# Rescheduled expert feed-forward interleave in a fused cross-attention and mixture-of-experts block, with extra PSUM banks and a separate drain for the last batch

A Trainium2 kernel in raw Bass, reviewed for correctness before it was run.

## The reference

~~~python
import numpy as np
import jax
import jax.numpy as jnp
def _softmax(x, axis=-1):
    return jax.nn.softmax(x, axis=axis)
def _gelu(x):
    return jax.nn.gelu(x, approximate=True)
def _silu(x):
    return jax.nn.silu(x)
def _sigmoid(x):
    return jax.nn.sigmoid(x)
def _layernorm(x, axis=-1, eps=1e-05):
    m = jnp.mean(x, axis=axis, keepdims=True)
    v = jnp.var(x, axis=axis, keepdims=True)
    return (x - m) / jnp.sqrt(v + eps)
def _scatter_add(tgt, idx, src, axis=0):
    return tgt.at[idx].add(src)
def _segment_sum(src, seg, n):
    return jax.ops.segment_sum(src, seg, n)
kernel_name = 'mk_flamingo_gated_d1_seqx_r8_d2055e'
def setup_inputs(seed: int=0):
    np.random.seed(seed)
    _w = jnp.asarray
    def _rec_inputs():
        import jax
        import jax.numpy as jnp
        _rk = jax.random.key(seed)
        x = -0.0002928 + 1 * jax.random.normal(jax.random.fold_in(_rk, 1), (4, 256, 128), jnp.float32)
        _lenS = 256 - jax.random.randint(jax.random.fold_in(_rk, 7), (4,), 0, max(1, 256 // 4) + 1, jnp.int32)
        _lenS2 = 1601 - jax.random.randint(jax.random.fold_in(_rk, 8), (4,), 0, max(1, 1601 // 4) + 1, jnp.int32)
        _ctx_1024P = jax.random.normal(jax.random.fold_in(_rk, 11), (4, 16, 128), jnp.float32)
        _ctx_1024c = jax.random.dirichlet(jax.random.fold_in(_rk, 511), 0.3 * jnp.ones((16,), jnp.float32), (4, 1601))
        _ctx_1024t = jnp.einsum('bsk,bkd->bsd', _ctx_1024c, _ctx_1024P)
        _ctx_1024t = _ctx_1024t * jax.lax.rsqrt(jnp.mean(jnp.square(_ctx_1024t)) + 1e-12) * 0.953939
        ctx_1024 = -1.39393e-06 + 0.999914 * (_ctx_1024t + 0.3 * jax.random.normal(jax.random.fold_in(_rk, 611), (4, 1601, 128), jnp.float32))
        _validS = jnp.arange(256)[None, :] < _lenS[:, None]
        _validS2 = jnp.arange(1601)[None, :] < _lenS2[:, None]
        _causal = jnp.tril(jnp.ones((256, 256), dtype=bool))
        mask_1x1xSxS2_if1 = jnp.where(jnp.ones((1, 1, 256, 1601), dtype=bool), 1, 0).astype(jnp.int32)
        _g = jax.random.normal(jax.random.fold_in(_rk, 9001), (2, 1), jnp.float32)
        _g = jnp.sign(_g) * jnp.maximum(jnp.abs(_g), 1.0) + (_g == 0) * 1.0
        g_xattn = _g[0]
        g_ffn = _g[1]
        return (x, ctx_1024, mask_1x1xSxS2_if1, g_xattn, g_ffn)
    x, ctx_1024, mask_1x1xSxS2_if1, g_xattn, g_ffn = _rec_inputs()
    def _L0_xattn_setup():
        import jax, jax.numpy as jnp
        import numpy as np
        import math
        H = 16
        D_MODEL = 128
        B, S = (2, 256)
        key = jax.random.key(seed)
        ks = jax.random.split(key, 7)
        q = jax.random.normal(ks[0], (B, S, D_MODEL), dtype=jnp.float32)
        k = jax.random.normal(ks[1], (B, S, D_MODEL), dtype=jnp.float32)
        v = jax.random.normal(ks[2], (B, S, D_MODEL), dtype=jnp.float32)
        mask = jnp.ones((1, 1, S, S), dtype=jnp.int32)
        sc = 1.0 / math.sqrt(D_MODEL)
        W_Q = jax.random.normal(ks[3], (D_MODEL, D_MODEL), dtype=jnp.float32) * sc
        W_K = jax.random.normal(ks[4], (D_MODEL, D_MODEL), dtype=jnp.float32) * sc
        W_V = jax.random.normal(ks[5], (D_MODEL, D_MODEL), dtype=jnp.float32) * sc
        W_T = jax.random.normal(ks[6], (D_MODEL, D_MODEL), dtype=jnp.float32) * sc
        return {'q': q, 'k': k, 'v': v, 'mask': mask, 'W_Q': W_Q, 'W_K': W_K, 'W_V': W_V, 'W_T': W_T}
    _L0_xattn_all = _L0_xattn_setup()
    _L0_xattn_in = {k: v for k, v in _L0_xattn_all.items() if k in ('W_Q', 'W_K', 'W_V', 'W_T')}
    del _L0_xattn_all
    def _L0_ffn_setup():
        import jax, jax.numpy as jnp
        import numpy as np
        HIDDEN = 128
        INTER = 256
        NUM_EXPERTS = 8
        TOPK = 2
        STD = 0.02
        key = jax.random.key(seed)
        k1, k2, k3, k4 = jax.random.split(key, 4)
        return {'hidden_states': jax.random.normal(k1, (1, 256, HIDDEN), dtype=jnp.float32), 'w1': jax.random.normal(k2, (NUM_EXPERTS, 2 * INTER, HIDDEN), dtype=jnp.float32) * STD, 'w2': jax.random.normal(k3, (NUM_EXPERTS, HIDDEN, INTER), dtype=jnp.float32) * STD, 'router_w': jax.random.normal(k4, (NUM_EXPERTS, HIDDEN), dtype=jnp.float32) * STD}
    _L0_ffn_all = _L0_ffn_setup()
    _L0_ffn_in = {k: v for k, v in _L0_ffn_all.items() if k in ('w1', 'w2', 'router_w')}
    del _L0_ffn_all
    return {'x': x, 'ctx_1024': ctx_1024, 'mask_1x1xSxS2_if1': mask_1x1xSxS2_if1, 'g_xattn': g_xattn, 'g_ffn': g_ffn, 'L0_xattn_W_Q': _L0_xattn_in['W_Q'], 'L0_xattn_W_K': _L0_xattn_in['W_K'], 'L0_xattn_W_V': _L0_xattn_in['W_V'], 'L0_xattn_W_T': _L0_xattn_in['W_T'], 'L0_ffn_w1': _L0_ffn_in['w1'], 'L0_ffn_w2': _L0_ffn_in['w2'], 'L0_ffn_router_w': _L0_ffn_in['router_w']}
def reference(x, ctx_1024, mask_1x1xSxS2_if1, g_xattn, g_ffn, L0_xattn_W_Q, L0_xattn_W_K, L0_xattn_W_V, L0_xattn_W_T, L0_ffn_w1, L0_ffn_w2, L0_ffn_router_w):
    import jax
    import jax.numpy as jnp
    def _L0_xattn_ref(q, k, v, mask, W_Q, W_K, W_V, W_T):
        import jax, jax.numpy as jnp
        import numpy as np
        import math
        H = 16
        D_MODEL = 128
        B, S = (2, 256)
        def split_heads(x):
            Bq, Sq, Dq = x.shape
            return x.reshape(Bq, Sq, H, Dq // H).transpose(0, 2, 1, 3)
        Q = split_heads(q @ W_Q)
        K = split_heads(k @ W_K)
        V = split_heads(v @ W_V)
        d_k = Q.shape[-1]
        score = jnp.einsum('bhqd,bhkd->bhqk', Q, K) / math.sqrt(d_k)
        score = jnp.where(mask == 0, jnp.float32(-1000000000.0), score)
        attn = jax.nn.softmax(score, axis=-1)
        out = jnp.einsum('bhqk,bhkd->bhqd', attn, V)
        out = out.transpose(0, 2, 1, 3).reshape(q.shape[0], q.shape[1], D_MODEL)
        return out @ W_T
    def _L0_ffn_ref(hidden_states, w1, w2, router_w):
        import jax, jax.numpy as jnp
        import numpy as np
        HIDDEN = 128
        INTER = 256
        NUM_EXPERTS = 8
        TOPK = 2
        STD = 0.02
        orig_shape = hidden_states.shape
        dtype = hidden_states.dtype
        x = hidden_states.reshape(-1, orig_shape[-1])
        E = w1.shape[0]
        gating = x @ router_w.T
        probs = jax.nn.softmax(gating.astype(jnp.float32), axis=-1)
        topk_w, sel = jax.lax.top_k(probs, TOPK)
        topk_w = topk_w.astype(dtype)
        combine = (jax.nn.one_hot(sel, E, dtype=dtype) * topk_w[..., None]).sum(axis=1)
        h = jnp.einsum('td,eid->tei', x, w1)
        gate = jax.nn.silu(h[..., :INTER])
        y = h[..., INTER:] * gate
        out = jnp.einsum('tei,ehi,te->th', y, w2, combine)
        return out.reshape(orig_shape)
    x = x + jnp.tanh(g_xattn[0]) * _L0_xattn_ref(_layernorm(x, axis=-1), ctx_1024, ctx_1024, mask_1x1xSxS2_if1, L0_xattn_W_Q, L0_xattn_W_K, L0_xattn_W_V, L0_xattn_W_T)
    x = x + jnp.tanh(g_ffn[0]) * _L0_ffn_ref(_layernorm(x, axis=-1), L0_ffn_w1, L0_ffn_w2, L0_ffn_router_w)
    return x
_drawn_inputs = setup_inputs
def setup_inputs(seed=0):
    import zlib
    import numpy as np
    out = dict(_drawn_inputs(seed))
    spreads = {}
    factors = {'L0_ffn_w1': 8.0, 'L0_ffn_w2': 8.0, 'L0_ffn_router_w': 8.0}
    for name, (base, spread) in spreads.items():
        noise = np.random.default_rng([zlib.crc32(name.encode()), seed]).standard_normal(out[name].shape)
        drawn = base * np.exp(spread * noise) if base else spread * noise
        out[name] = jnp.asarray(drawn.astype(out[name].dtype))
    for name, factor in factors.items():
        out[name] = (out[name] * factor).astype(out[name].dtype)
    return out
~~~

## The kernel before

This version passed the check below.

Parts that the change does not touch are left out, as marked.

~~~python
from contextlib import ExitStack
import numpy as np
import concourse.bass as bass
from concourse import mybir
FP32, BF16 = mybir.dt.float32, mybir.dt.bfloat16
I32, U32 = mybir.dt.int32, mybir.dt.uint32
ALU, ACT, AX = mybir.AluOpType, mybir.ActivationFunctionType, mybir.AxisListType
P = 128
B, S, D = 4, 256, 128
SK = 1601
H, DH = 16, 8
E, INTER = 8, 256
QH = 4
NQ = H // QH
QT = S // P
KT = -(-SK // P)
TAIL = SK - (KT - 1) * P
PARTS = 3
ROWS = PARTS * PARTS * DH
NEG = ROWS
KR = ROWS + PARTS
BANK = 512
CH = -(-SK // BANK)
CW = [min(BANK, SK - c * BANK) for c in range(CH)]
HALF = QH * QT // 2
MAXB = 3
CHUNKS = 2 * (HALF * (CH - 1) + 1)
STEPS = (KT + 1) // 2
SLOTS = QH * (STEPS - 1) + QH // 2
LEAD = 10
TILES = INTER // P
NT = E * TILES
VW = 32
EPS = 1e-5
MASKED = -float(2 ** 100)
SCALE = 1.0 / float(np.sqrt(DH))
S_OCOPY, S_OTR, S_ONORM = 3, 5, 6
S_MTR, S_MCOPY = 20, 21
S_HT, S_HTCOPY, S_PROJ, S_X1, S_XN, S_XNTR, S_XNCOPY, S_ROUTE, S_TOP = 9, 11, 13, 14, 16, 18, 20, 22, 24
TILE_AT = [1 + n * ((NQ - 1) * SLOTS - 6) // NT for n in range(NT)]
DOWN_AFTER = 3
def hold(eng, sem, n):
    if not isinstance(n, int) or n > 0:
        eng.wait_ge(sem, n)
class Chain:
    def __init__(self, eng, sem, start=0):
        self.eng, self.sem, self.n = eng, sem, start
    def link(self, ins):
        ins.then_inc(self.sem, 1)
        self.n = self.n + 1
        self.eng.wait_ge(self.sem, self.n)
def following(b, q, by=1):
    return (b + (q + by) // NQ, (q + by) % NQ)
# ... lines 54 to 58 left out
def bank_free(n):
    return MAXB if n >= MAXB else next(CHUNKS + n - m for m in reversed(range(CHUNKS)) if m % MAXB == n)
def expert_work(q, s, after=0):
    return [n for n in range(NT) if TILE_AT[n] + after == (q - 1) * SLOTS + s]
def experts_done(q, s):
    return sum(TILE_AT[TILES * e + TILES - 1] + DOWN_AFTER < (q - 1) * SLOTS + s for e in range(E))
def value_tiles(s):
    at = [QH * (t // 2) + QH + 1 + 2 * (t % 2) for t in range(KT - 1)] + [SLOTS + 2]
    return [(at[t] // SLOTS, t) for t in range(KT) if at[t] % SLOTS == s]
def block_kernel(nc, x, ctxT, mask, maskT, g_x, g_f, W_Q, W_K, W_V, W_T, w1T, w2T, rT, out):
    es = ExitStack()
    sb = lambda name, shape, dt: es.enter_context(nc.sbuf_tensor(name, shape, dt))
    ps = lambda name, dt=FP32: es.enter_context(nc.psum_tensor(name, [P, BANK * 4 // (2 if dt == BF16 else 4)], dt))
    sem = lambda name: es.enter_context(nc.semaphore(name))
    with es:
        k_parts_dram = nc.dram_tensor("k_parts", [B, H, PARTS, DH, SK], BF16).ap()
        q_parts_dram = nc.dram_tensor("q_parts", [H, PARTS, PARTS, DH, B * S], BF16).ap()
        wq, wk, wv, wt = (sb(n, [P, D], FP32) for n in ("wq", "wk", "wv", "wt"))
        w2 = sb("w2", [P, E, TILES, D], FP32)
        wr = sb("wr", [P, E], FP32)
        gates = sb("gates", [P, 2], FP32)
# ... lines 80 to 112 left out
        heads = sb("heads", [P, QT, D], FP32)
        x1 = sb("x1", [P, QT, D], FP32)
        stats2 = sb("stats2", [P, QT, 6], FP32)
        meanvar2 = sb("meanvar2", [P, QT, 2], FP32)
        rstd2 = sb("rstd2", [P, QT], FP32)
        logits = sb("logits", [P, QT, E], FP32)
        top = sb("top", [P, QT, 8], FP32)
        top_i = sb("top_i", [P, QT, 8], U32)
        top_f = sb("top_f", [P, QT, 8], FP32)
        rel = sb("rel", [P, QT, E], FP32)
        expo = sb("expo", [P, QT, E], FP32)
        first_hot = sb("first_hot", [P, QT, E], FP32)
        second_hot = sb("second_hot", [P, QT, E], FP32)
        total = sb("total", [P, QT], FP32)
        combine = sb("combine", [P, QT, E], FP32)
        w1 = sb("w1", [P, E, 2 * INTER], FP32)
        late = sb("late", [P, 12 * S], FP32)
        headsT, xn2T, gated = (late[:, i * S:(i + 1) * S] for i in range(3))
        x_b, xn2 = (late[:, i * S:(i + 1) * S].rearrange("p (t d) -> p t d", d=D) for i in (3, 4))
        th = late[:, 5 * S:7 * S].rearrange("p (n s) -> p n s", s=S)
        inner = late[:, 7 * S:11 * S].rearrange("p (n s) -> p n s", s=S)
        mask_in = w1[:, :, :].rearrange("p e i -> p (e i)").bitcast(I32).rearrange("p (g k) -> p g k", g=2)
        spare = probs[:, :, :].rearrange("p a b -> p (a b)")
        xn = spare[:, 0:B * S].rearrange("p (t d) -> p t d", d=D)
        xnT = spare[:, B * S:2 * B * S]
        q_split = spare[:, 2 * B * S:4 * B * S].bitcast(BF16)[:, 0:PARTS * B * S].rearrange("p (c t) -> p c t", c=PARTS)
        split1 = late[:, :].bitcast(BF16)[:, 0:PARTS * SK].rearrange("p (c k) -> p c k", c=PARTS)
        splits = [split0, split1]
        max_bank = [ps(f"max_bank{i}") for i in range(MAXB)]
        score_bank = [ps("score_bank0"), ps("score_bank1")]
        pv_bank = ps("pv_bank")
        up_bank = ps("up_bank")
        down_bank = ps("down_bank")
        down_b = down_bank[:, :].bitcast(BF16)
        cuts = [(0, c) for c in range(CH)] + [(None, c) for c in range(2)] + [(b, c) for b in range(1, B) for c in range(CH)]
        cut_banks = score_bank + [pv_bank]
        cuts = [(b, c, cut_banks[i % 3], q_split if b is None else splits[b % 2],
                 slice(c * BANK, c * BANK + (BANK if b is None else CW[c]))) for i, (b, c) in enumerate(cuts)]
        last_cut = [max(i for i, x in enumerate(cuts) if x[0] == b) for b in range(B)]
        last_q_cut = max(i for i, x in enumerate(cuts) if x[0] is None)
        pieces = [piece for b in range(2, B) for piece in
                  [("K", last_cut[b] - (CH - 1) + c) for c in range(CH)] + [("V", (b, g)) for g in range(4)]]
        early = [(0, 0, n) for n in range(CHUNKS)] + [(0, 1, n) for n in range(LEAD)]
        ld_x, ld_wk, ld_wv, ld_w, ld_fw, ld_mask = (
            sem("ld_x"), sem("ld_wk"), sem("ld_wv"), sem("ld_w"), sem("ld_fw"), sem("ld_mask"))
        ld_ctx = [sem("ld_ctx0"), sem("ld_ctx1")]
        const_ready, ident_ready, neg_ready = sem("const_ready"), sem("ident_ready"), sem("neg_ready")
        zeroed = sem("zeroed")
        rows_ready = sem("rows_ready")
        ln_step, rstd_ready, xn_ready = sem("ln_step"), sem("rstd_ready"), sem("xn_ready")
        xnT_ready, xnT_copied = sem("xnT_ready"), sem("xnT_copied")
        proj_ready, hi_ready, rest_ready, mid_ready, lo_ready = (
            sem("proj_ready"), sem("hi_ready"), sem("rest_ready"), sem("mid_ready"), sem("lo_ready"))
        v_ready, v_by_act, v_by_dve = sem("v_ready"), sem("v_by_act"), sem("v_by_dve")
        q_stored, k_stored, ones_rows = sem("q_stored"), [sem(f"k_stored{i}") for i in range(2)], sem("ones_rows")
# ... lines 168 to 182 left out
        xn2T_ready, xn2T_copied, route_ready = sem("xn2T_ready"), sem("xn2T_copied"), sem("route_ready")
        rel_ready, expo_ready, route_step = sem("rel_ready"), sem("expo_ready"), sem("route_step")
        up_ready, th_ready, gated_step, inner_ready = sem("up_ready"), sem("th_ready"), sem("gated_step"), sem("inner_ready")
        down_ready, down_used, out_stored = sem("down_ready"), sem("down_used"), sem("out_stored")
        block = es.enter_context(nc.Block())
        @block.sync
        def _(sp):
# ... lines 190 to 245 left out
            sp.wait_ge(mask_done, 4)
            sp.dma_start(w1[:, :, :], w1T.rearrange("d (e i) -> d e i", e=E)).then_inc(ld_fw, 16)
            sp.dma_start(w2[:, :, :, :], w2T.rearrange("e (t p) h -> p e t h", p=P)).then_inc(ld_fw, 16)
            sp.dma_start(wt[:, :], W_T).then_inc(ld_fw, 16)
# ... lines 250 to 252 left out
            sp.wait_ge(k_stored[1], 16 * PARTS * 2)
            def units(b, tail, attn, last):
                for q in range(NQ):
                    u = NQ * b + q
                    if q == 0 and tail:
                        if not isinstance(b, int) or b >= 2:
                            sp.wait_ge(down_used, E * (b - 1))
                            sp.dma_start(out_rows[b - 2], x1[:, :, :]).then_inc(out_stored, 16)
                        hold(sp, var_ready, b - 1)
                        sp.dma_start(x_b[:, :, :], x[b - 1].rearrange("(t p) d -> p t d", p=P)).then_inc(x_b_in, 16)
# ... lines 263 to 274 left out
            units(B, True, False, True)
            sp.wait_ge(down_used, E * B)
            sp.dma_start(out_rows[B - 1], x1[:, :, :]).then_inc(out_stored, 16)
            sp.wait_ge(out_stored, 16 * B)
        @block.gpsimd
        def _(pool):
# ... lines 281 to 337 left out
            negate(0, 0)
            def units(b, tail, attn, last):
                for q in range(NQ):
                    u = NQ * b + q
# ... lines 342 to 359 left out
        def _(act):
            def first_part(i):
                b, c, bank, parts, cols = cuts[i]
                act.wait_ge(proj_ready, i + 1)
                if b is not None and b >= 2 and c == 0:
                    act.wait_ge(k_stored[b % 2], 16 * PARTS)
                nc.scalar.copy(parts[:, 0, cols], bank[:, 0:cols.stop - cols.start]).then_inc(hi_ready, 1)
            def second_part(i):
                _, _, _, parts, cols = cuts[i]
                act.wait_ge(rest_ready, i + 1)
                nc.scalar.copy(parts[:, 1, cols], rest[:, i % 2, 0:cols.stop - cols.start]).then_inc(mid_ready, 1)
            def cut_all(group):
# ... lines 372 to 376 left out
            for b in range(B):
                cut_all(range(last_cut[b] - (CH - 1), last_cut[b] + 1))
                if b == 0:
                    for g in range(2):
                        act.wait_ge(xnT_ready, g + 1)
                        nc.scalar.copy(xnT[:, g * BANK:(g + 1) * BANK], (up_bank, down_bank)[g][:, :]).then_inc(xnT_copied, 1)
                    cut_all(range(last_q_cut - 1, last_q_cut + 1))
                    act.wait_ge(ld_w, 16 * 3)
                    nc.scalar.activation(gate_t[:, :], gates[:, :], ACT.Tanh).then_inc(gate_step, 1)
                for g in (0, 2):
                    act.wait_ge(v_ready, 4 * b + g + 1)
                    nc.scalar.copy(values[:, b, 4 * g:4 * g + 4, :],
                                   up_bank[:, :].rearrange("p (t n) -> p t n", n=D)).then_inc(v_by_act, 1)
            def exponentials(b, q, s):
                n = NQ * SLOTS * b + SLOTS * q + s
                act.wait_ge(scores_ready, n + 1)
                if s % QH == 0:
                    t, u = s // QH, NQ * b + q
                    if t == STEPS - 1:
                        hold(act, pv_done, KT * u)
                    elif t < 2:
                        hold(act, pv_done, KT * (u - 1) + 2 * (STEPS - 1 - 2 + t + 1))
                    else:
                        act.wait_ge(pv_done, KT * u + 2 * (t - 1))
                if s < QH * (STEPS - 1):
                    nc.scalar.activation(probs[:, s % (2 * QH), :], score_bank[s % 2][:, :], ACT.Exp,
                                         scale=SCALE).then_inc(probs_ready, 1)
                else:
                    nc.scalar.activation(probs_tail[0:TAIL, s % QH, :], score_bank[s % 2][0:TAIL, :], ACT.Exp,
                                         scale=SCALE).then_inc(probs_ready, 1)
            def neg_copy(b, q):
                act.wait_ge(neg_T, NQ * b + q + 1)
                hold(act, neg_in, 16 * PARTS * (NQ * b + q))
                nc.scalar.copy(neg_rows[:, :], down_b[0:PARTS * QH, 0:S]).then_inc(neg_rows_ready, 1)
            neg_copy(0, 0)
            def units(b, tail, attn, last):
                for q in range(NQ):
                    u = NQ * b + q
                    for s in range(SLOTS):
                        if attn:
                            exponentials(b, q, s)
                        if s == S_OCOPY and not (q == 0 and not tail) and (attn or q == 0):
                            act.wait_ge(pv_done, KT * u)
                            hold(act, out_T, u - 1)
                            nc.scalar.copy(head_outT[:, :], pv_bank[:, 0:S]).then_inc(out_copied, 1)
                        if s == S_MCOPY and attn and not (last and q == NQ - 1):
                            neg_copy(*following(b, q))
                        if tail and q == 0 and s == S_HTCOPY:
                            act.wait_ge(hT_ready, b)
                            nc.scalar.copy(headsT[:, :], up_bank[:, 0:S]).then_inc(hT_copied, 1)
                        if tail and q == 0 and s == S_XNCOPY:
                            act.wait_ge(xn2T_ready, b)
                            nc.scalar.copy(xn2T[:, :], up_bank[:, 0:S]).then_inc(xn2T_copied, 1)
                        if tail and q == 1 and s == 0:
                            act.wait_ge(rel_ready, b)
                            nc.scalar.activation(expo[:, :, :], rel[:, :, :], ACT.Exp).then_inc(expo_ready, 1)
                        for n in expert_work(q, s, 1) if tail else ():
                            g = NT * (b - 1) + n
                            act.wait_ge(up_ready, g + 1)
                            hold(act, inner_ready, g - 1)
                            nc.scalar.activation(th[:, n % 2, :], up_bank[:, 0:S], ACT.Tanh,
                                                 scale=0.5).then_inc(th_ready, 1)
            units(0, False, True, False)
            units(1, True, True, False)
            with act.Fori(2, B - 1) as b:
                units(b, True, True, False)
            units(B - 1, True, True, True)
            units(B, True, False, True)
        @block.vector
        def _(dve):
            dve.wait_ge(ld_x, 16)
            for i in range(B * QT):
                nc.vector.bn_stats(stats[:, i, :], xs[:, i, :]).then_inc(ln_step, 1)
            for i in range(B * QT):
# ... lines 451 to 453 left out
            for i in range(B * QT):
                nc.vector.tensor_scalar(xn[:, i, :], xs[:, i, :], meanvar[:, i, 0:1], rstd[:, i:i + 1],
                                        ALU.subtract, ALU.mult).then_inc(xn_ready, 1)
            def masks(g):
                if g < QT:
# ... lines 459 to 479 left out
            def v_copy(b, g):
                if g == 1:
                    dve.wait_ge(v_ready, 4 * b + 2)
                    nc.vector.tensor_copy(values[:, b, 4:8, :],
                                          down_bank[:, :].rearrange("p (t n) -> p t n", n=D)).then_inc(v_by_dve, 1)
                if g == 3:
                    dve.wait_ge(v_ready, 4 * b + 4)
                    nc.vector.tensor_copy(values[0:TAIL, b, KT - 1, :], down_bank[0:TAIL, 0:D]).then_inc(v_by_dve, 1)
            for i in range(last_q_cut + 1):
                cut_rest(i)
# ... lines 490 to 499 left out
            dve.wait_ge(flag_sum, 1)
            nc.vector.tensor_copy(any_masked[:, :], down_bank[0:1, 0:1]).then_inc(flag_ready, 1)
            def chunk(b, q, n):
                dve.wait_ge(chunk_ready, NQ * CHUNKS * b + CHUNKS * q + n + 1)
# ... lines 504 to 517 left out
            for m, (b, q, n) in enumerate(early):
# ... lines 519 to 524 left out
                if m == 18:
                    dve.wait_ge(gate_step, 1)
                    nc.vector.tensor_scalar(gate_t[:, 1:2], gate_t[:, 1:2], 0.5, None, ALU.mult).then_inc(gates_ready, 1)
                    dve.wait_ge(const_ready, 3)
                    nc.vector.tensor_copy(iota_f[:, :], iota_i[:, :]).then_inc(gates_ready, 1)
            def normalise(u, q):
# ... lines 531 to 537 left out
                nc.vector.tensor_tensor(dst, src[:, :, :, 0:DH], denom[:, :, :, None].broadcast_to([P, QT, QH, DH]),
                                        ALU.mult).then_inc(heads_ready, 1)
            batch_of = [0]
            def residual(b):
# ... lines 542 to 554 left out
            def norm2(b):
                dve.wait_ge(rstd2_ready, b)
                for t in range(QT):
                    last = nc.vector.tensor_scalar(xn2[:, t, :], x1[:, t, :], meanvar2[:, t, 0:1], rstd2[:, t:t + 1],
                                                   ALU.subtract, ALU.mult)
                last.then_inc(xn2_ready, 1)
            def top2(b):
                dve.wait_ge(route_ready, b)
                steps = Chain(dve, route_step, 9 * (b - 1))
                steps.link(nc.vector.tensor_copy(logits[:, :, :], down_bank[:, 0:QT * E].rearrange("p (t e) -> p t e", e=E)))
                for t in range(QT):
                    m = nc.vector.max(top[:, t, :], logits[:, t, :])
                steps.link(m)
                for t in range(QT):
                    m = nc.vector.max_index(top_i[:, t, :], top[:, t, :], logits[:, t, :])
                steps.link(m)
                nc.vector.tensor_tensor(rel[:, :, :], logits[:, :, :], top[:, :, 0:1].broadcast_to([P, QT, E]),
                                        ALU.subtract).then_inc(rel_ready, 1)
                steps.link(nc.vector.tensor_copy(top_f[:, :, :], top_i[:, :, :]))
            def weights(b):
                steps = Chain(dve, route_step, 9 * (b - 1) + 4)
                iota = iota_f[:, None, :].broadcast_to([P, QT, E])
                nc.vector.tensor_tensor(first_hot[:, :, :], iota, top_f[:, :, 0:1].broadcast_to([P, QT, E]), ALU.is_equal)
                steps.link(nc.vector.tensor_tensor(second_hot[:, :, :], iota, top_f[:, :, 1:2].broadcast_to([P, QT, E]),
                                                   ALU.is_equal))
                dve.wait_ge(expo_ready, b)
                nc.vector.reduce_sum(total[:, :], expo[:, :, :], axis=AX.X)
                steps.link(nc.vector.tensor_tensor(first_hot[:, :, :], first_hot[:, :, :], second_hot[:, :, :], ALU.add))
                nc.vector.reciprocal(total[:, :], total[:, :])
                steps.link(nc.vector.tensor_tensor(first_hot[:, :, :], first_hot[:, :, :], expo[:, :, :], ALU.mult))
                steps.link(nc.vector.tensor_scalar(total[:, :], total[:, :], gate_t[:, 1:2], None, ALU.mult))
                steps.link(nc.vector.tensor_tensor(combine[:, :, :], first_hot[:, :, :],
                                                   total[:, :, None].broadcast_to([P, QT, E]), ALU.mult))
            def gate_tile(b, n):
                g = NT * (b - 1) + n
                dve.wait_ge(th_ready, g + 1)
                steps = Chain(dve, gated_step, g)
                steps.link(nc.vector.scalar_tensor_tensor(gated[:, :], th[:, n % 2, :], 1.0, up_bank[:, 0:S],
                                                          ALU.add, ALU.mult))
                hold(dve, down_ready, E * (b - 1) + n // TILES - 1)
                nc.vector.tensor_tensor(inner[:, n % 4, :], gated[:, :], up_bank[:, S:2 * S], ALU.mult).then_inc(inner_ready, 1)
            def add_expert(b, e):
                g = E * (b - 1) + e
                dve.wait_ge(down_ready, g + 1)
                hold(dve, down_used, g)
                for t in range(QT):
                    last = nc.vector.scalar_tensor_tensor(x1[:, t, :], down_bank[:, t * D:(t + 1) * D],
                                                          combine[:, t, e:e + 1], x1[:, t, :], ALU.mult, ALU.add)
                last.then_inc(down_used, 1)
            def units(b, tail, attn, last):
                for q in range(NQ):
                    u = NQ * b + q
                    for s in range(SLOTS):
                        if attn:
                            by, n = divmod(s + LEAD, CHUNKS)
                            if not (last and q + 1 + by >= NQ):
                                chunk(*following(b, q, 1 + by), n)
                        if s == S_ONORM and not (q == 0 and not tail) and (attn or q == 0):
                            batch_of[0] = b
                            normalise(u - 1, (q - 1) % NQ)
                        if tail and q == 0:
                            if s == S_X1:
                                residual(b)
                            if s == S_XN:
                                norm2(b)
                            if s == S_TOP:
                                top2(b)
                        if tail and q == 1 and s == 1:
                            weights(b)
                        for n in expert_work(q, s, 2) if tail else ():
                            gate_tile(b, n)
                        for n in expert_work(q, s, DOWN_AFTER + 1) if tail else ():
                            if n % TILES == TILES - 1:
                                add_expert(b, n // TILES)
            units(0, False, True, False)
            units(1, True, True, False)
            with dve.Fori(2, B - 1) as b:
                units(b, True, True, False)
            units(B - 1, True, True, True)
            units(B, True, False, True)
        @block.tensor
        def _(pe):
            def project(i):
                b, c, bank, _, cols = cuts[i]
                if b is None:
                    pe.wait_ge(xnT_copied, c + 1)
                    w, src = wq, xnT[:, cols]
                else:
                    if c == 0:
                        pe.wait_ge(ld_ctx[b % 2], 16 * (b // 2 + 1))
                    w, src = wk, ctx_in[:, b % 2, cols]
                hold(pe, rest_ready, i - 2)
                nc.tensor.matmul(bank[:, 0:cols.stop - cols.start], w[:, :], src, start=True, stop=True).then_inc(proj_ready, 1)
            def project_values(b, g):
                if b == 0 and g < 2:
                    pe.wait_ge(xnT_copied, g + 1)
                else:
                    pe.wait_ge(v_by_dve if g % 2 else v_by_act, 2 * b + g // 2)
                for t in range(4 * g, min(4 * g + 4, KT)):
                    w = P if t < KT - 1 else TAIL
                    v = nc.tensor.matmul((up_bank, down_bank)[g % 2][0:w, (t % 4) * D:(t % 4 + 1) * D],
                                         ctx_in[:, b % 2, t * P:t * P + w], wv[:, :], start=True, stop=True)
                v.then_inc(v_ready, 1)
# ... lines 658 to 661 left out
            for i in range(B * QT):
                pe.wait_ge(xn_ready, i + 1)
                bank = (up_bank, down_bank)[i // 4]
                last = nc.tensor.transpose(bank[:, (i % 4) * P:(i % 4 + 1) * P], xn[:, i, :], ident[:, :])
                if i % 4 == 3:
                    last.then_inc(xnT_ready, 1)
# ... lines 668 to 684 left out
            def attention(with_mask):
# ... lines 686 to 698 left out
                def scores(b, q, s):
# ... lines 700 to 702 left out
                    for i in range(2):
# ... lines 704 to 708 left out
                        if with_mask:
                            last = nc.tensor.matmul(dst, ident_neg[0:w, 0:w], masked_k[0:w, t, :], start=False, stop=True)
                    last.then_inc(scores_ready, 1)
                def probs_v(u, q, kt):
                    pe.wait_ge(probs_ready, SLOTS * u + min(QH * (kt // 2 + 1), SLOTS))
                    if kt == 0:
                        pe.wait_ge(values_ready, 2 * (u + 1))
                        hold(pe, out_copied, u)
                    w = P if kt < KT - 1 else TAIL
                    for j in range(QH):
                        if kt < KT - 1:
                            p = probs[:, QH * (kt // 2 % 2) + j, (kt % 2) * S:(kt % 2 + 1) * S]
                        else:
                            p = probs_tail[0:w, j // 2, (j % 2) * S:(j % 2 + 1) * S]
                        last = nc.tensor.matmul(pv_bank[VW * j:VW * (j + 1), 0:S], value_t[q % 2][0:w, kt, j, :], p,
                                                start=kt == 0, stop=kt == KT - 1)
                    last.then_inc(pv_done, 1)
                def neg_transpose(b, q):
                    u = NQ * b + q
                    pe.wait_ge(neg_parts_ready, u + 1)
                    for t in range(QT):
                        last = nc.tensor.transpose(down_b[0:PARTS * QH, t * P:(t + 1) * P],
                                                   neg_parts[:, t, :, :].rearrange("p c j -> p (c j)"), ident_b[:, :])
                    last.then_inc(neg_T, 1)
                def down_bank_free(b, tail, q, s, attn, last):
                    u = NQ * b + q
                    hold(pe, heads_ready, (u if s > S_OTR else u - 1) if attn or q == 0 else NQ * b)
                    if attn:
                        pe.wait_ge(neg_rows_ready, u + 2 if s > S_MTR and not (last and q == NQ - 1) else u + 1)
                    if tail:
                        hold(pe, down_used, E * (b - 1) + experts_done(q, s))
                        if q == 0 and s > S_ROUTE or q > 0:
                            pe.wait_ge(rel_ready, b)
                        elif q == 0 and s > S_PROJ:
                            pe.wait_ge(var_ready, b)
                def expert_up(b, n):
                    e, i = n // TILES, n % TILES
                    hold(pe, inner_ready, NT * (b - 1) + n)
                    if n == 0:
                        pe.wait_ge(xn2T_copied, b)
                    for k in range(2):
                        last = nc.tensor.matmul(up_bank[:, k * S:(k + 1) * S], w1[:, e, k * INTER + i * P:k * INTER + (i + 1) * P],
                                                xn2T[:, :], start=True, stop=True)
                    last.then_inc(up_ready, 1)
                def expert_down(b, e):
                    pe.wait_ge(inner_ready, NT * (b - 1) + TILES * (e + 1))
                    for t in range(QT):
                        for i in range(TILES):
                            last = nc.tensor.matmul(down_bank[:, t * D:(t + 1) * D],
                                                    inner[:, (TILES * e + i) % 4, t * P:(t + 1) * P], w2[:, e, i, :],
                                                    start=i == 0, stop=i == TILES - 1)
                    last.then_inc(down_ready, 1)
                def tail_slot(b, s):
                    if s == S_HT:
                        pe.wait_ge(ld_fw, 16 * 4)
                        pe.wait_ge(heads_ready, NQ * b)
                        hold(pe, inner_ready, NT * (b - 1))
                        for t in range(QT):
                            last = nc.tensor.transpose(up_bank[:, t * P:(t + 1) * P], heads[:, t, :], ident[:, :])
                        last.then_inc(hT_ready, 1)
                    if s == S_PROJ:
                        pe.wait_ge(hT_copied, b)
                        for t in range(QT):
                            last = nc.tensor.matmul(down_bank[:, t * D:(t + 1) * D], headsT[:, t * P:(t + 1) * P], wt[:, :],
                                                    start=True, stop=True)
                        last.then_inc(attn_ready, 1)
                    if s == S_XNTR:
                        pe.wait_ge(xn2_ready, b)
                        for t in range(QT):
                            last = nc.tensor.transpose(up_bank[:, t * P:(t + 1) * P], xn2[:, t, :], ident[:, :])
                        last.then_inc(xn2T_ready, 1)
                    if s == S_ROUTE:
                        pe.wait_ge(xn2T_copied, b)
                        for t in range(QT):
                            last = nc.tensor.matmul(down_bank[:, t * E:(t + 1) * E], xn2T[:, t * P:(t + 1) * P], wr[:, :],
                                                    start=True, stop=True)
                        last.then_inc(route_ready, 1)
                def units(b, tail, attn, last):
                    for q in range(NQ):
                        u = NQ * b + q
                        for s in range(SLOTS):
                            before = not (q == 0 and not tail) and (attn or q == 0)
                            if attn:
                                scores(b, q, s)
                                by, n = divmod(s + LEAD, CHUNKS)
                                if not (last and q + 1 + by >= NQ):
                                    chunk(*following(b, q, 1 + by), n)
                            for back, kt in value_tiles(s):
                                if before if back else attn:
                                    probs_v(u - back, (q - back) % NQ, kt)
                            if s == S_OTR and before:
                                pe.wait_ge(out_copied, u)
                                down_bank_free(b, tail, q, s, attn, last)
                                for t in range(QT):
                                    tr = nc.tensor.transpose(down_bank[:, t * P:(t + 1) * P],
                                                             head_outT[:, t * P:(t + 1) * P], ident[:, :])
                                tr.then_inc(out_T, 1)
                            if s == S_MTR and attn and not (last and q == NQ - 1):
                                down_bank_free(b, tail, q, s, attn, last)
                                neg_transpose(*following(b, q))
                            if tail and q == 0:
                                if s in (S_PROJ, S_ROUTE):
                                    down_bank_free(b, tail, q, s, attn, last)
                                tail_slot(b, s)
                            for n in expert_work(q, s) if tail else ():
                                expert_up(b, n)
                            for n in expert_work(q, s, DOWN_AFTER) if tail else ():
                                if n % TILES == TILES - 1:
                                    down_bank_free(b, tail, q, s, attn, last)
                                    expert_down(b, n // TILES)
                for m, (b, q, n) in enumerate(early):
                    chunk(b, q, n)
                    if m % 2 and m // 2 < len(pieces):
                        kind, what = pieces[m // 2]
                        project(what) if kind == "K" else project_values(*what)
                pe.wait_ge(v_by_act, 2 * B)
                pe.wait_ge(v_by_dve, 2 * B)
                pe.wait_ge(rest_ready, len(cuts))
                neg_transpose(0, 0)
                if with_mask:
                    pe.wait_ge(mask_done, 4)
                units(0, False, True, False)
                units(1, True, True, False)
                with pe.Fori(2, B - 1) as b:
                    units(b, True, True, False)
                units(B - 1, True, True, True)
                units(B, True, False, True)
            with pe.If(masked != 0):
                attention(True)
            with pe.Else():
                attention(False)
def kernel(**inputs):
    import concourse.bacc as bacc
    from concourse.bass_utils import run_bass_kernel_spmd
    a = {k: np.asarray(v) for k, v in inputs.items()}
    mask = a["mask_1x1xSxS2_if1"][0, 0]
    arrays = {
        "x": a["x"],
        "ctxT": a["ctx_1024"].transpose(0, 2, 1),
        "mask": mask,
# ... lines 849 to 854 left out
        "W_T": a["L0_xattn_W_T"],
        "w1T": a["L0_ffn_w1"].reshape(E * 2 * INTER, D).T,
        "w2T": a["L0_ffn_w2"].transpose(0, 2, 1),
        "rT": a["L0_ffn_router_w"].T,
# ... lines 859 to 861 left out
    args = [nc.dram_tensor(k, v.shape, mybir.dt.from_np(v.dtype), kind="ExternalInput").ap() for k, v in arrays.items()]
    out = nc.dram_tensor("out", (B, S, D), FP32, kind="ExternalOutput").ap()
# ... lines 864 to 867 left out
~~~

## The change

The change shortens the chain of the expert feed-forward that is interleaved with attention. Tanh and gating now run in the same slot as their up-projection, the gated buffer is doubled, the head-output and negated-maximum transposes move one slot earlier, and each expert's down-projection moves further behind its tiles. For the last batch, where no attention remains, the experts leave the slot schedule and run as a drain loop. That loop rotates over three up banks and four down banks, reusing the score and maximum banks.

~~~diff
--- before.py
+++ after.py
@@ -33,13 +33,13 @@
 VW = 32
 EPS = 1e-5
 MASKED = -float(2 ** 100)
 SCALE = 1.0 / float(np.sqrt(DH))
-S_OCOPY, S_OTR, S_ONORM = 3, 5, 6
-S_MTR, S_MCOPY = 20, 21
+S_OCOPY, S_OTR, S_ONORM = 3, 4, 5
+S_MTR, S_MCOPY = 19, 20
 S_HT, S_HTCOPY, S_PROJ, S_X1, S_XN, S_XNTR, S_XNCOPY, S_ROUTE, S_TOP = 9, 11, 13, 14, 16, 18, 20, 22, 24
-TILE_AT = [1 + n * ((NQ - 1) * SLOTS - 6) // NT for n in range(NT)]
-DOWN_AFTER = 3
+TILE_AT = [3 + n * ((NQ - 1) * SLOTS - 6) // NT for n in range(NT)]
+DOWN_AFTER = 5
 def hold(eng, sem, n):
     if not isinstance(n, int) or n > 0:
         eng.wait_ge(sem, n)
 class Chain:
@@ -126,9 +126,9 @@
         total = sb("total", [P, QT], FP32)
         combine = sb("combine", [P, QT, E], FP32)
         w1 = sb("w1", [P, E, 2 * INTER], FP32)
         late = sb("late", [P, 12 * S], FP32)
-        headsT, xn2T, gated = (late[:, i * S:(i + 1) * S] for i in range(3))
+        headsT, xn2T, gated0, gated1 = (late[:, i * S:(i + 1) * S] for i in (0, 1, 2, 11))
         x_b, xn2 = (late[:, i * S:(i + 1) * S].rearrange("p (t d) -> p t d", d=D) for i in (3, 4))
         th = late[:, 5 * S:7 * S].rearrange("p (n s) -> p n s", s=S)
         inner = late[:, 7 * S:11 * S].rearrange("p (n s) -> p n s", s=S)
         mask_in = w1[:, :, :].rearrange("p e i -> p (e i)").bitcast(I32).rearrange("p (g k) -> p g k", g=2)
@@ -151,8 +151,9 @@
         last_cut = [max(i for i, x in enumerate(cuts) if x[0] == b) for b in range(B)]
         last_q_cut = max(i for i, x in enumerate(cuts) if x[0] is None)
         pieces = [piece for b in range(2, B) for piece in
                   [("K", last_cut[b] - (CH - 1) + c) for c in range(CH)] + [("V", (b, g)) for g in range(4)]]
+        up_banks, down_banks = [up_bank] + score_bank, [down_bank] + max_bank
         early = [(0, 0, n) for n in range(CHUNKS)] + [(0, 1, n) for n in range(LEAD)]
         ld_x, ld_wk, ld_wv, ld_w, ld_fw, ld_mask = (
             sem("ld_x"), sem("ld_wk"), sem("ld_wv"), sem("ld_w"), sem("ld_fw"), sem("ld_mask"))
         ld_ctx = [sem("ld_ctx0"), sem("ld_ctx1")]
@@ -408,8 +409,13 @@
                 act.wait_ge(neg_T, NQ * b + q + 1)
                 hold(act, neg_in, 16 * PARTS * (NQ * b + q))
                 nc.scalar.copy(neg_rows[:, :], down_b[0:PARTS * QH, 0:S]).then_inc(neg_rows_ready, 1)
             neg_copy(0, 0)
+            def tanh_tile(b, n, bank):
+                g = NT * (b - 1) + n
+                act.wait_ge(up_ready, g + 1)
+                hold(act, inner_ready, g - 1)
+                nc.scalar.activation(th[:, n % 2, :], bank[:, 0:S], ACT.Tanh, scale=0.5).then_inc(th_ready, 1)
             def units(b, tail, attn, last):
                 for q in range(NQ):
                     u = NQ * b + q
                     for s in range(SLOTS):
@@ -429,14 +435,10 @@
                             nc.scalar.copy(xn2T[:, :], up_bank[:, 0:S]).then_inc(xn2T_copied, 1)
                         if tail and q == 1 and s == 0:
                             act.wait_ge(rel_ready, b)
                             nc.scalar.activation(expo[:, :, :], rel[:, :, :], ACT.Exp).then_inc(expo_ready, 1)
-                        for n in expert_work(q, s, 1) if tail else ():
-                            g = NT * (b - 1) + n
-                            act.wait_ge(up_ready, g + 1)
-                            hold(act, inner_ready, g - 1)
-                            nc.scalar.activation(th[:, n % 2, :], up_bank[:, 0:S], ACT.Tanh,
-                                                 scale=0.5).then_inc(th_ready, 1)
+                        for n in expert_work(q, s) if tail else ():
+                            tanh_tile(b, n, up_bank if attn else up_banks[n % len(up_banks)])
             units(0, False, True, False)
             units(1, True, True, False)
             with act.Fori(2, B - 1) as b:
                 units(b, True, True, False)
@@ -584,22 +586,24 @@
                 steps.link(nc.vector.tensor_tensor(first_hot[:, :, :], first_hot[:, :, :], expo[:, :, :], ALU.mult))
                 steps.link(nc.vector.tensor_scalar(total[:, :], total[:, :], gate_t[:, 1:2], None, ALU.mult))
                 steps.link(nc.vector.tensor_tensor(combine[:, :, :], first_hot[:, :, :],
                                                    total[:, :, None].broadcast_to([P, QT, E]), ALU.mult))
-            def gate_tile(b, n):
+            def gate_tile(b, n, bank):
                 g = NT * (b - 1) + n
                 dve.wait_ge(th_ready, g + 1)
+                hold(dve, inner_ready, g - 1)
+                gated = (gated0, gated1)[n % 2]
                 steps = Chain(dve, gated_step, g)
-                steps.link(nc.vector.scalar_tensor_tensor(gated[:, :], th[:, n % 2, :], 1.0, up_bank[:, 0:S],
+                steps.link(nc.vector.scalar_tensor_tensor(gated[:, :], th[:, n % 2, :], 1.0, bank[:, 0:S],
                                                           ALU.add, ALU.mult))
                 hold(dve, down_ready, E * (b - 1) + n // TILES - 1)
-                nc.vector.tensor_tensor(inner[:, n % 4, :], gated[:, :], up_bank[:, S:2 * S], ALU.mult).then_inc(inner_ready, 1)
-            def add_expert(b, e):
+                nc.vector.tensor_tensor(inner[:, n % 4, :], gated[:, :], bank[:, S:2 * S], ALU.mult).then_inc(inner_ready, 1)
+            def add_expert(b, e, bank):
                 g = E * (b - 1) + e
                 dve.wait_ge(down_ready, g + 1)
                 hold(dve, down_used, g)
                 for t in range(QT):
-                    last = nc.vector.scalar_tensor_tensor(x1[:, t, :], down_bank[:, t * D:(t + 1) * D],
+                    last = nc.vector.scalar_tensor_tensor(x1[:, t, :], bank[:, t * D:(t + 1) * D],
                                                           combine[:, t, e:e + 1], x1[:, t, :], ALU.mult, ALU.add)
                 last.then_inc(down_used, 1)
             def units(b, tail, attn, last):
                 for q in range(NQ):
@@ -618,21 +622,29 @@
                             if s == S_XN:
                                 norm2(b)
                             if s == S_TOP:
                                 top2(b)
-                        if tail and q == 1 and s == 1:
+                        if tail and attn and q == 1 and s == 1:
                             weights(b)
-                        for n in expert_work(q, s, 2) if tail else ():
-                            gate_tile(b, n)
-                        for n in expert_work(q, s, DOWN_AFTER + 1) if tail else ():
+                        for n in expert_work(q, s) if tail and attn else ():
+                            gate_tile(b, n, up_bank)
+                        for n in expert_work(q, s, DOWN_AFTER + 1) if tail and attn else ():
                             if n % TILES == TILES - 1:
-                                add_expert(b, n // TILES)
+                                add_expert(b, n // TILES, down_bank)
             units(0, False, True, False)
             units(1, True, True, False)
             with dve.Fori(2, B - 1) as b:
                 units(b, True, True, False)
             units(B - 1, True, True, True)
             units(B, True, False, True)
+            for n in range(NT):
+                gate_tile(B, n, up_banks[n % len(up_banks)])
+                if n == 1:
+                    weights(B)
+                if n % TILES == 0 and n >= 2 * TILES:
+                    add_expert(B, n // TILES - 2, down_banks[(n // TILES - 2) % len(down_banks)])
+            for e in (E - 2, E - 1):
+                add_expert(B, e, down_banks[e % len(down_banks)])
         @block.tensor
         def _(pe):
             def project(i):
                 b, c, bank, _, cols = cuts[i]
@@ -740,22 +752,22 @@
                         if q == 0 and s > S_ROUTE or q > 0:
                             pe.wait_ge(rel_ready, b)
                         elif q == 0 and s > S_PROJ:
                             pe.wait_ge(var_ready, b)
-                def expert_up(b, n):
+                def expert_up(b, n, banks):
                     e, i = n // TILES, n % TILES
-                    hold(pe, inner_ready, NT * (b - 1) + n)
+                    hold(pe, inner_ready, NT * (b - 1) + n + 1 - len(banks))
                     if n == 0:
                         pe.wait_ge(xn2T_copied, b)
                     for k in range(2):
-                        last = nc.tensor.matmul(up_bank[:, k * S:(k + 1) * S], w1[:, e, k * INTER + i * P:k * INTER + (i + 1) * P],
+                        last = nc.tensor.matmul(banks[n % len(banks)][:, k * S:(k + 1) * S], w1[:, e, k * INTER + i * P:k * INTER + (i + 1) * P],
                                                 xn2T[:, :], start=True, stop=True)
                     last.then_inc(up_ready, 1)
-                def expert_down(b, e):
+                def expert_down(b, e, bank):
                     pe.wait_ge(inner_ready, NT * (b - 1) + TILES * (e + 1))
                     for t in range(QT):
                         for i in range(TILES):
-                            last = nc.tensor.matmul(down_bank[:, t * D:(t + 1) * D],
+                            last = nc.tensor.matmul(bank[:, t * D:(t + 1) * D],
                                                     inner[:, (TILES * e + i) % 4, t * P:(t + 1) * P], w2[:, e, i, :],
                                                     start=i == 0, stop=i == TILES - 1)
                     last.then_inc(down_ready, 1)
                 def tail_slot(b, s):
@@ -809,14 +821,14 @@
                             if tail and q == 0:
                                 if s in (S_PROJ, S_ROUTE):
                                     down_bank_free(b, tail, q, s, attn, last)
                                 tail_slot(b, s)
-                            for n in expert_work(q, s) if tail else ():
-                                expert_up(b, n)
-                            for n in expert_work(q, s, DOWN_AFTER) if tail else ():
+                            for n in expert_work(q, s) if tail and attn else ():
+                                expert_up(b, n, [up_bank])
+                            for n in expert_work(q, s, DOWN_AFTER) if tail and attn else ():
                                 if n % TILES == TILES - 1:
                                     down_bank_free(b, tail, q, s, attn, last)
-                                    expert_down(b, n // TILES)
+                                    expert_down(b, n // TILES, down_bank)
                 for m, (b, q, n) in enumerate(early):
                     chunk(b, q, n)
                     if m % 2 and m // 2 < len(pieces):
                         kind, what = pieces[m // 2]
@@ -832,8 +844,18 @@
                 with pe.Fori(2, B - 1) as b:
                     units(b, True, True, False)
                 units(B - 1, True, True, True)
                 units(B, True, False, True)
+                def last_down(e):
+                    pe.wait_ge(down_used, E * (B - 1) + max(0, e + 1 - len(down_banks)))
+                    if e == 0:
+                        pe.wait_ge(rel_ready, B)
+                    expert_down(B, e, down_banks[e % len(down_banks)])
+                for n in range(NT):
+                    expert_up(B, n, up_banks)
+                    if n % TILES == TILES - 1 and n > TILES:
+                        last_down(n // TILES - 1)
+                last_down(E - 1)
             with pe.If(masked != 0):
                 attention(True)
             with pe.Else():
                 attention(False)
~~~

## The check

The check is the build for the chip, then a run in the instruction-level simulator with its race detector on. The run must end, and the outputs must be finite and agree with the reference within bounds. The ways it can end:

A. it passes
B. a data race: two accesses to the same memory (SBUF, PSUM or DRAM) that nothing orders, a PSUM bank conflict among them
C. a semaphore race: a wait that different increments can meet, or an increment or clear that is not ordered with a wait and can change what the wait sees
D. deadlock or hang: instructions wait on each other for ever, whether the build finds the cycle, the simulator stops, or the run times out
E. NaN or inf turns up in an output or on the way
F. wrong values: finite, but they differ from the reference by more than the check allows
G. a read of memory that was never written or still holds another tile's data, or an access out of bounds
H. the build refuses the kernel: no space, an operand or instruction that the hardware rules do not allow, or a check of the builder such as low-precision accumulation
I. the chip stops the program with an error

## The review, before the run

Constants: SLOTS = 26, NT = 16, TILES = 2. The new TILE_AT is 3, 7, 12, 16, 21, 25, 30, 34, 39, 43, 48, 52, 57, 61, 66, 70.

**Checked and found safe**
- `up_bank` with attention: `expert_up` waits for `inner_ready` at NT(b-1)+n, so every earlier tile has been consumed. S_HT waits for NT(b-1).
- `th`: ACT holds `inner_ready` at g-1, so tile g-2 is finished before its slot is rewritten.
- `gated0`/`gated1`: `hold(dve, inner_ready, g - 1)` covers reuse two tiles later. `gated1` is `late` slice 11. `split1` ends near column 2402, below 2816, and `inner` ends at 2816.
- `inner`, four deep: tile n waits for n//2-1 downs. Three tiles span at least 13 slots against DOWN_AFTER = 5, so no cycle forms.
- Drain up banks: tile n waits for n-2 finished tiles, which is right for three banks. The `xn2T_copied` wait follows all the ACT exponentials, so the score banks are free.
- Drain down banks: expert e waits for e-3 uses, right for four banks. The `inner_ready` waits follow every DVE read of the maximum banks.
- Drain order: PE runs down 0 after up 3, then down 1 after up 5. DVE tile 4 needs down 0, tile 6 needs down 1, and down 4 needs add 0, which follows tile 4. No cycle.
- `weights(B)` runs after tile 1. ACT issues `expo` before any tanh of that batch, and the first add comes after tile 4.
- The last add falls at 70+6 = 76, inside the limit of 77. Each expert is added once, so `down_used` reaches E*B.
- S_OCOPY 3, S_OTR 4, S_ONORM 5: the last value product is issued in slot 2, so these steps do not wait in a circle.

**Least trusted: `down_bank`**

This bank is shared by head transposes, negated-maximum transposes, projection, routing and expert downs. `down_bank_free` decides what PE awaits by comparing slot numbers: `hold(pe, heads_ready, (u if s > S_OTR else u - 1) ...)`. The strict comparison is correct for the transpose itself. It is correct for an expert down only if none lands in slot S_OTR.

Downs occur at TILE_AT of odd tiles plus 5: 12, 21, 30, 39, 48, 57, 66, 75. As (q, s) these are (1,12), (1,21), (2,4), (2,13), (2,22), (3,5), (3,14), (3,23). Previously they were (1,8), (1,17), (2,0), (2,9), (2,18), (3,1), (3,10), (3,19) with S_OTR = 5 and S_MTR = 20, so none coincided. Now expert 2's down is at (2,4), and S_OTR is 4.

Trace b = 1, q = 2, u = 6, s = 4. PE transposes `head_outT` into `down_bank[:, 0:256]` and raises `out_T` to 6. In the same slot it reaches `expert_work(q, s, DOWN_AFTER)` with n = 5. `down_bank_free` sees s = 4, not above S_OTR, and waits only for `heads_ready` 5.

The other waits do not help. `neg_rows_ready` is awaited at u+1, `down_used` at two experts, and `rel_ready` is long satisfied. `expert_down` waits for six tiles, the last gated at (1,25).

PE therefore writes expert 2 over `down_bank[:, 0:256]`. DVE's `normalise(5)`, in slot 5, is released by `out_T` = 6 and reads the transposed heads from that bank. Its `heads_ready` increment to 6 is the missing edge. The PE write and the DVE read are unordered on the same bytes.

The same happens at u = 10 and u = 14. The Trainium skill, page "PSUM — Partial Sum Buffer", says a TensorE write concurrent with a VectorE access to one bank and quadrant is a collision, so the order has to come from semaphores.

The heads would also be numerically wrong, but the race detector should report the unordered pair first. The first occurrence is in the first tail batch, well before the drain. Nothing waits for ever: DVE reads whatever is in the bank and goes on.

Chances: A 4%, B 87%, C 1%, D 2%, E 1%, F 4%, G 0.5%, H 0.3%, I 0.2%.

Forecast: B

## The result

The version gave wrong values.

~~~text
output 0 (4, 256, 128): relative error 3.992e+00 (under 2e-2 is asked for); farthest at (1, 58, 87): 1165.920654296875 for -1.7860260009765625
~~~

## The repair

A later version passed the same check. Against the failing version:

~~~diff
--- before.py
+++ after.py
@@ -21,29 +21,29 @@
 KR = ROWS + PARTS
 BANK = 512
 CH = -(-SK // BANK)
 CW = [min(BANK, SK - c * BANK) for c in range(CH)]
 HALF = QH * QT // 2
 MAXB = 3
 CHUNKS = 2 * (HALF * (CH - 1) + 1)
 STEPS = (KT + 1) // 2
 SLOTS = QH * (STEPS - 1) + QH // 2
-LEAD = 10
+LEAD = 9
 TILES = INTER // P
 NT = E * TILES
 VW = 32
 EPS = 1e-5
 MASKED = -float(2 ** 100)
 SCALE = 1.0 / float(np.sqrt(DH))
-S_OCOPY, S_OTR, S_ONORM = 3, 4, 5
+S_OCOPY, S_OTR, S_ONORM = 3, 5, 6
 S_MTR, S_MCOPY = 19, 20
 S_HT, S_HTCOPY, S_PROJ, S_X1, S_XN, S_XNTR, S_XNCOPY, S_ROUTE, S_TOP = 9, 11, 13, 14, 16, 18, 20, 22, 24
-TILE_AT = [3 + n * ((NQ - 1) * SLOTS - 6) // NT for n in range(NT)]
+TILE_AT = [2 + n * ((NQ - 1) * SLOTS - 7) // NT for n in range(NT)]
 DOWN_AFTER = 5
 def hold(eng, sem, n):
     if not isinstance(n, int) or n > 0:
         eng.wait_ge(sem, n)
 class Chain:
     def __init__(self, eng, sem, start=0):
         self.eng, self.sem, self.n = eng, sem, start
     def link(self, ins):
         ins.then_inc(self.sem, 1)
@@ -619,19 +619,19 @@
                         if tail and q == 0:
                             if s == S_X1:
                                 residual(b)
                             if s == S_XN:
                                 norm2(b)
                             if s == S_TOP:
                                 top2(b)
                         if tail and attn and q == 1 and s == 1:
                             weights(b)
-                        for n in expert_work(q, s) if tail and attn else ():
+                        for n in expert_work(q, s, 1) if tail and attn else ():
                             gate_tile(b, n, up_bank)
                         for n in expert_work(q, s, DOWN_AFTER + 1) if tail and attn else ():
                             if n % TILES == TILES - 1:
                                 add_expert(b, n // TILES, down_bank)
             units(0, False, True, False)
             units(1, True, True, False)
             with dve.Fori(2, B - 1) as b:
                 units(b, True, True, False)
             units(B - 1, True, True, True)
~~~

## Which parts matter

Each of these was run through the same check:

- only the part of the repair at lines 30 to 30 (from `LEAD = 10`) of the failing version: gave wrong values, as before
- only the part of the repair at lines 37 to 40 (from `S_OCOPY, S_OTR, S_ONORM = 3, 4, 5`) of the failing version: passed the check
- only the part of the repair at lines 628 to 628 (from `for n in expert_work(q, s) if tail and attn else ():`) of the failing version: gave wrong values, as before

## Why

Expert 2's down-projection overwrites the transposed head outputs in `down_bank` before VectorE reads them. The overwrite happens in a fixed order, so the check saw wrong numbers and no race.

**The arithmetic.** SLOTS is 26. The new `TILE_AT` is 3 + floor(4.5n), and a down-projection follows its odd tile by `DOWN_AFTER = 5`. For n = 5 that is 25 + 5 = 30, which is q = 2, s = 4. The change also sets `S_OTR` to 4, so PE does two things in that slot. First it transposes `head_outT` into `down_bank[:, 0:256]` and raises `out_T`. Then, later in the same slot, it calls `expert_down`, whose `start=i == 0` matmuls overwrite the same 256 columns.

The guard does not stop it. `hold(pe, heads_ready, (u if s > S_OTR else u - 1) ...)` sees 4 > 4 as false and waits for u - 1, the count from before this unit's normalisation. The old schedule put no down-projection in slot 5, its `S_OTR`, so the strict comparison never mattered.

**Why the values are wrong and no race is reported.** Take b = 1, q = 2, u = 6. In slot 5 VectorE runs `chunk(...)` before `normalise(u - 1, ...)`. With LEAD = 10 that is chunk 15 of q = 3, and its wait is for `chunk_ready` 104 + 78 + 15 + 1 = 198. PE issues 36 early chunks and then one per slot, so number 198 is issued in slot 5 of u = 6, after the down-projection at the end of slot 4. PE completes matmuls in program order.

The write is therefore finished before the read, on every run. `normalise` then takes expert sums for the head values, and for the denominators too if they come from the same transposed columns; the lines that set `src` and `denom` are left out. The ordering relies on PE's `chunk` raising `chunk_ready` once per call; its body is left out, but VectorE's wait formula counts that way.

The corrupted heads are those of unit 5, batch 1, q = 1. The same happens in batches 2 and 3, and not in batch 0, since `units(0, False, True, False)` has no tail. The message's farthest element, 1165.9 for -1.8 in batch 1, fits a division by an unrelated and possibly small number. One printed element does not confirm the other batches.

**The repair.** Lines 37 to 40 alone passed. `LEAD = 9` alone and the later `gate_tile` slot alone still gave wrong values, so neither is the cure. Within lines 37 to 40 the runs do not separate `S_OTR` from `TILE_AT`, but the arithmetic does.

- The new `TILE_AT` is 2 + n*71//16. Downs then fall at 11, 20, 29, 38, 46, 55, 64 and 73, which are slots 11, 20, 3, 12, 20, 3, 12 and 21. None is 4, 5 or 19, so this line alone should remove the clash (not run).
- `S_OTR = 5` alone would move the clash: the failing schedule has a down at 57, which is (3, 5) (not run).

With the repair, a down in slot 3 is followed at the transpose by a wait for `down_used` that counts it, and later downs wait for `heads_ready` u. That is a cure for this schedule. The strict comparison remains, and another schedule could meet it again.

Awaiting `heads_ready` u inside the failing slot would not be a repair. On PE that wait comes before the slot-5 chunk, and on VectorE the slot-5 chunk comes before `normalise`, so the two would wait for each other (not run).

## On a chip

It would do harm on a chip too: the down-projection lands in `down_bank` before the normalisation reads it, so the heads are wrong on every run with no error. This rests on the code's semaphore order and on the Trainium skill's PSUM page, which says that matmuls complete in program order; no chip run is shown.

## The review in hindsight

The review found the very slot, the comparison and the buffer: expert 2's down at (2,4) with `S_OTR` 4. It then chose letter B, giving F only 4%.

The step that went wrong is "The PE write and the DVE read are unordered on the same bytes." It treated `out_T` as the only thing that releases `normalise` and did not look at what VectorE does earlier in slot 5. The printed VectorE `units` loop calls `chunk(...)` before the `S_ONORM` test, and `chunk` begins with `dve.wait_ge(chunk_ready, ...)`.

Both loops take the chunk from the same `divmod(s + LEAD, CHUNKS)`, and CHUNKS equals SLOTS, so the chunk that VectorE awaits in a slot is the one that PE issues in the same slot. PE's slot-5 chunk comes after its slot-4 down-projection. That edge orders the write before the read, and it turns the missing `heads_ready` wait into a certain wrong value. The review's remark that the heads "would also be numerically wrong" was the actual outcome.

## What to carry to other kernels

When a slot schedule is retuned, list every slot in which a shared PSUM bank is written and look for equal slots, because a guard written as `s > S_X` takes its earlier branch when s equals S_X, which is wrong for work issued after that step in the same slot. After finding a missing wait, follow the other semaphores the two engines exchange before calling it a race. An unrelated wait may order the two accesses the wrong way round, which gives steady wrong values and leaves a race detector nothing to report.
